# A change to a kernel

A Trainium2 kernel in raw Bass. Each change is traced through the code before it is run; then its result is given, and at the end why.

## The inputs

From the reference program:

~~~python
kernel_name = 'mk_adj_resnorm_d2_adj_r2_d1f286'
~~~

The reference program's inputs, by name, type and shape:

~~~text
x: float32 [128, 64, 256]
adj: bool [128, 64, 64]
L0_gnn_Wq: float32 [256, 256]
L0_gnn_bq: float32 [256]
L0_gnn_Wk: float32 [256, 256]
L0_gnn_bk: float32 [256]
L0_gnn_Wv: float32 [256, 256]
L0_gnn_bv: float32 [256]
L0_gnn_Wo: float32 [256, 256]
L0_gnn_bo: float32 [256]
L1_gnn_W: float32 [4, 256, 256]
L1_gnn_bW: float32 [4, 256]
L1_gnn_attn: float32 [4, 256, 256]
L1_gnn_A_w: float32 [256, 1024]
L1_gnn_fc_w: float32 [256, 256]
L1_gnn_g1_w: float32 [256, 256]
L1_gnn_g2_w: float32 [256, 256]
L1_gnn_gbias: float32 [256]
~~~

## The kernel

This version passes the check below. Parts that the changes do not touch are left out, as marked.

~~~python
import numpy as np
import concourse.bass as bass
from concourse import mybir
from contextlib import ExitStack
F32 = mybir.dt.float32
F32R = mybir.dt.float32r
BF16 = mybir.dt.bfloat16
U8 = mybir.dt.uint8
ACT = mybir.ActivationFunctionType
ALU = mybir.AluOpType
AX = mybir.AxisListType
GRAPHS, S, D = 128, 64, 256
P = 128
HEADS, HD = 8, 32
H2 = 4
NG = 8
NP = NG // 2
TOK = NG * S
GROUPS = GRAPHS // NG
DC = D // P
JB = HEADS // 2
KC = H2 * DC
# ... lines 23 to 25 left out
BANKS = 4
# ... lines 27 to 33 left out
def stage_kernel(nc, x, xT, adjS, adjT, masks, eye, wq, bq, wk, bk, wv, bv, wo, bo,
                 Wn, WT, bWrow, attn, AwT, fcn, fcT, g1T, g2T, gb, out):
    ctx = ExitStack()
    with ctx:
        def sem(name):
            return ctx.enter_context(nc.semaphore(name))
        place = [0]
        def at(name, shape, dt, offset):
            return nc.alloc_sbuf_tensor_at(name, shape, dt, offset=offset)
# ... lines 43 to 52 left out
        def sb(name, shape, dt=F32):
            return at(name, shape, dt, region(size(shape, dt)))
        def pair(name, shape):
            return sb(name + "_hi", shape, F32R), sb(name + "_lo", shape, F32R)
        Wq, Wk, Wv, Wo = (pair(n, [P, DC, D]) for n in ("wq", "wk", "wv", "wo"))
        Wt = pair("wt", [P, DC, H2 * D])
        G = pair("g", [P, DC, H2 * D])
        FF = pair("ff", [P, DC, 2 * D])
        Aw = pair("aw", [P, KC, D])
        G2 = pair("g2", [P, DC, D])
        U = pair("u", [P, DC, P])
        bias_q, bias_k, bias_v = (sb(n, [P, DC]) for n in ("bias_q", "bias_k", "bias_v"))
        r_bias = sb("r_bias", [P, KC])
# ... lines 66 to 72 stand in the diff
        eye2 = sb("eye2", [P, S])
        half = sb("half", [P, NP])
        r_x, r_qk, r_S, r_PT = region(8192), region(8192), region(8192), region(8192)
        r_T, r_Wh, r_gate, r_s = region(32768), region(16384), region(8192), region(8192)
        x_hi = at("x_hi", [P, DC, TOK], F32R, r_x)
        x_lo = at("x_lo", [P, DC, TOK], F32R, r_x + 4096)
# ... lines 79 to 93 left out
        Wh = at("Wh", [P, NP, H2 * D], F32, r_Wh)
        gate = at("gate", [P, NP, 2 * D], F32, r_gate)
# ... lines 96 to 102 left out
        adjS_u8 = sb("adjS_u8", [P, NG, S], U8)
        adj_or = sb("adj_or", [P, NG, S], BF16)
        mask_dyn = adj_or
        adjT_u8 = sb("adjT_u8", [P, NP, P], U8)
# ... lines 107 to 112 left out
        stats2 = sb("stats2", [P, NP, 6])
        mv2 = sb("mv2", [P, NP, 2])
        rstd2 = sb("rstd2", [P, NP])
        W_nat = at("W_nat", [P, DC, H2, D + 1], F32, r_T)
        attn_nat = at("attn_nat", [P, DC, H2, D], F32, r_T + 8256)
        M1 = at("M1", [P, DC, H2, D + 1], F32, r_T + 16448)
# ... lines 119 to 125 stand in the diff
        raw_A = at("raw_A", [P, KC, D], F32, r_Wh + 8192)
        raw_fc = at("raw_fc", [P, DC, D], F32, r_gate)
        raw_g2 = at("raw_g2", [P, DC, D], F32, r_gate + 2048)
        raw_m = at("raw_m", [P, JB - 1, S], F32, r_gate + 4096)
        assert base + place[0] <= nc.sbuf_usable_end, (base, place[0], nc.sbuf_usable_end)
        bankA = [ctx.enter_context(nc.psum_tensor(f"bankA{b}", [P, 512], F32)) for b in range(BANKS)]
# ... lines 132 to 143 stand in the diff
            sem(n) for n in ("max_ready", "exp_ready", "sum_ready", "den_ready", "probs_ready"))
# ... lines 145 to 151 stand in the diff
        e_ready, res_ready, stats2_ready, mv2_ready, var2_ready, rstd2_ready, out_ready = (
            sem(n) for n in ("e_ready", "res_ready", "stats2_ready", "mv2_ready", "var2_ready",
                             "rstd2_ready", "out_ready"))
        def spot(tiles, name):
            n = tiles.index(name)
            return n % BANKS, n // BANKS, len(tiles[n % BANKS::BANKS])
# ... lines 158 to 175 left out
        def filled(ins, which, name):
            ins.then_inc(FULL[which][spot(TILES[which], name)[0]], 1)
        def await_tile(eng, which, name, g):
            b, count = before(which, name, g)
            eng.wait_ge(FULL[which][b], count + 1)
            return BANK[which][b]
        def take(ins, which, name):
            ins.then_inc(TAKEN[which][spot(TILES[which], name)[0]], 1)
        def await_taken(eng, which, name, g):
# ... lines 185 to 192 stand in the diff
                    continue
# ... lines 194 to 200 stand in the diff
            for first in (("N", "x"), ("N", "qk"), ("setup", "g1 fc"), ("N", "v")):
                if first in run:
                    run[first](0)
            steps(0, None, True, run)
            steps(1, 0, True, run)
            with eng.Fori(2, GROUPS - 1) as i:
# ... lines 207 to 213 stand in the diff
        def of_graph(t, c, b):
            return t[:, c, :].rearrange("p (q b s) -> p q b s", q=NP, b=2)[:, :, b, :]
        block = ctx.enter_context(nc.Block())
        @block.sync
        def _(sp):
            def load(dst, src, s):
                sp.dma_start(dst, src).then_inc(s, 16)
            def xT_load(g):
                load(x_raw[:], xT[bass.ds(g, 1)].rearrange("o p c t -> (o p) c t"), xT_in)
            def adjS_load(g):
                for half_ in range(2):
# ... lines 225 to 248 stand in the diff
            load(raw_g2[:], g2T, late_in)
            def adjT_load(g):
                if not isinstance(g, int) or g > 0:
# ... lines 252 to 258 stand in the diff
            def next_loads(g):
                for c in range(DC):
                    for b in range(2):
                        await_taken(sp, "A", f"attn{c}{b}", g - 1)
                carried(sp)
                xT_load(g)
                sp.wait_ge(or_ready, g)
                carried(sp)
                adjS_load(g)
            def x_next(g):
                sp.wait_ge(h_ready, g * NP)
                carried(sp)
                x_load(g)
            def store(g):
                sp.wait_ge(out_ready, g * NP + NP)
                carried(sp)
                sp.dma_start(out[bass.ds(g, 1)].rearrange("o p t d -> t (o p) d"), res[:]).then_inc(stored, 16)
# ... lines 276 to 292 stand in the diff
            def product(out, a, b, asel, bsel, first, last):
                pe.matmul(out, asel(a[0]), bsel(b[1]), start=first, stop=False)
                pe.matmul(out, asel(a[1]), bsel(b[0]), start=False, stop=False)
                return pe.matmul(out, asel(a[0]), bsel(b[0]), start=False, stop=last)
            def dense(out, terms):
# ... lines 298 to 349 stand in the diff
                        p = 2 * t2 + q
                        ins = dense(bank_of("A", f"v{t2}")[:, q * D:q * D + D], [
                            ((x_hi, x_lo), Wv, lambda t, k=k: t[:, k, p * P:p * P + P], lambda t, k=k: t[:, k, :])
                            for k in range(DC)])
# ... lines 354 to 359 stand in the diff
                    pe.matmul(bank_of("A", f"score{j}")[:].rearrange("p (b t) -> p b t", b=NG), identb[:], m,
                              start=True, stop=False, skip_group_check=True)
                for n in ("q0", "q1", "k0", "k1"):
                    await_taken(pe, "A", n, g)
                for b in range(NG):
                    for c in range(DC):
                        for j in range(JB):
                            rows = slice(HD * j, HD * j + HD)
                            ins = pe.matmul(bank_of("A", f"score{j}")[c * S:c * S + S, b * S:b * S + S],
# ... lines 369 to 372 left out
            def probs_T(g):
                for j in range(JB):
                    pe.wait_ge(probs_ready, g * JB + (j + 1))
                    claim(pe, "A", f"probT{j}", g)
                    for p in range(NP):
                        ins = pe.transpose(bank_of("A", f"probT{j}")[:, p * P:p * P + P], probs[:, j, p * P:p * P + P], ident[:])
                    end(ins, "A", f"probT{j}")
            def attention(g):
                for j in range(JB):
                    await_taken(pe, "A", f"probT{j}", g)
                for t2 in range(2):
                    await_taken(pe, "A", f"v{t2}", g)
                for c in range(DC):
# ... lines 386 to 388 left out
                    for p in range(NP):
                        for j in range(JB):
                            for b in range(2):
                                ins = pe.matmul(bank_of("A", f"attn{c}{b}")[HD * j:HD * j + HD, p * S:p * S + S],
                                                v[b * S:b * S + S, p, c * P + HD * j:c * P + HD * j + HD],
                                                PT[b * S:b * S + S, j, p, c * S:c * S + S], start=True, stop=True)
# ... lines 395 to 400 stand in the diff
                for t2 in range(2):
                    claim(pe, "A", f"y{t2}", g)
                    for q in range(2):
                        p = 2 * t2 + q
                        ins = dense(bank_of("A", f"y{t2}")[:, q * D:q * D + D], [
                            ((at_hi, at_lo), Wo, lambda t, k=k: t[:, k, p * P:p * P + P], lambda t, k=k: t[:, k, :])
                            for k in range(DC)])
                    end(ins, "A", f"y{t2}")
            def transposed(src, which, names):
                for c in range(DC):
                    claim(pe, which, names[c], names[2])
                    for p in range(NP):
# ... lines 413 to 418 stand in the diff
                        ins = pe.matmul(bank[:, 0:D], fc_nat[:, oc, c * P:c * P + P], g1_raw[:, oc, :],
                                        start=oc == 0, stop=oc == DC - 1)
                    filled(ins, "A", f"hT{c}")
            def h_T(g):
# ... lines 423 to 428 stand in the diff
                end(dense(bank_of("B", "s")[:], [
                    (U, (hT_hi, hT_lo), lambda t, k=k: t[:, k, :], lambda t, k=k: t[:, k, :])
                    for k in range(DC)]), "B", "s")
                for n in range(KC):
                    claim(pe, "B", f"T{n}", g)
# ... lines 434 to 436 left out
            def W_h(g):
                for p in range(NP):
                    for name, w, off in (("WhL", Wt, 0), ("WhR", Wt, 2 * D), ("gate", FF, 0)):
                        claim(pe, "B", f"{name}{p}", g)
                        end(dense(bank_of("B", f"{name}{p}")[:], [
                            ((hT_hi, hT_lo), w, lambda t, k=k: t[:, k, p * P:p * P + P],
                             lambda t, k=k: t[:, k, off:off + 2 * D]) for k in range(DC)]), "B", f"{name}{p}")
            def adj_scores(g):
                for n in range(KC - BANKS, KC):
                    await_taken(pe, "B", f"T{n}", g)
# ... lines 447 to 451 left out
            def cat(g):
                for name in ("WhL2", "WhR2", "WhL3", "WhR3"):
                    await_taken(pe, "B", name, g)
                pe.wait_ge(A_ready, g * NP + NP)
                for n in range(KC):
                    claim(pe, "B", f"cat{n}", g)
                    for p in range(NP):
                        ins = pe.matmul(bank_of("B", f"cat{n}")[:, p * P:p * P + P], Wh[:, p, n * P:n * P + P],
                                        Abuf[:, p, n // DC, :], start=True, stop=True)
                    end(ins, "B", f"cat{n}")
            def h_a(g):
                for t2 in range(2):
                    claim(pe, "B", f"ha{t2}", g)
                    for q in range(2):
                        p = 2 * t2 + q
                        for k in range(KC):
                            if p == 0:
                                await_taken(pe, "B", f"cat{k}", g)
                            ins = product(bank_of("B", f"ha{t2}")[:, q * D:q * D + D], (cat_hi, cat_lo), Aw,
                                          lambda t: t[:, k, p * P:p * P + P], lambda t: t[:, k, :], k == 0, k == KC - 1)
                    end(ins, "B", f"ha{t2}")
            def ha_T(g):
                for t2 in range(2):
                    await_taken(pe, "B", f"ha{t2}", g)
                transposed(ha, "B", ("haT0", "haT1", g))
            def gate_z(g):
                for c in range(DC):
                    await_taken(pe, "B", f"haT{c}", g)
                for t2 in range(2):
                    claim(pe, "B", f"z{t2}", g)
                    for q in range(2):
                        p = 2 * t2 + q
                        ins = dense(bank_of("B", f"z{t2}")[:, q * D:q * D + D], [
# ... lines 485 to 508 stand in the diff
                        bank = await_tile(act, "A", f"{n}{c}", g)
                        take(act.activation(dst[:, c, :], bank[:], ACT.Identity, bias=bias[:, c:c + 1]),
                             "A", f"{n}{c}")
            def values(g):
                for t2 in range(2):
                    bank = await_tile(act, "A", f"v{t2}", g)
                    take(act.activation(v[:, 2 * t2:2 * t2 + 2, :], bank[:].rearrange("p (q d) -> p q d", q=2),
                                        ACT.Copy), "A", f"v{t2}")
            def exps(g):
                for j in range(JB):
                    await_taken(act, "A", f"score{j}", g)
                    act.activation(probs[:, j, :], probs[:, j, :], ACT.Exp, scale=SCALE).then_inc(exp_ready, 1)
            def probs_T(g):
                for j in range(JB):
                    bank = await_tile(act, "A", f"probT{j}", g)
                    take(act.activation(PT[:, j, :, :], bank[:].rearrange("p (q s) -> p q s", q=NP), ACT.Copy),
                         "A", f"probT{j}")
            def attention(g):
                for c in range(DC):
                    for b in range(2):
                        bank = await_tile(act, "A", f"attn{c}{b}", g)
                        act.activation(of_graph(at_hi, c, b), bank[:, 0:NP * S].rearrange("p (q s) -> p q s", q=NP),
                                       ACT.Identity, bias=bias_v[:, c:c + 1]).then_inc(at_hi_ready, 1)
            def h_T(g):
                for c in range(DC):
                    bank = await_tile(act, "A", f"hT{c}", g)
                    act.activation(hT_hi[:, c, :], bank[:], ACT.Copy).then_inc(hT_hi_ready, 1)
            def T_and_s(g):
                bank = await_tile(act, "B", "s", g)
                if not isinstance(g, int) or g > 0:
                    act.wait_ge(s_ready, g * H2)
                take(act.activation(s_row[:], bank[:], ACT.Identity, bias=s0[:, 0:1]), "B", "s")
                for n in range(KC):
# ... lines 542 to 547 stand in the diff
                    act.activation(Abuf[:, p, :, :], Abuf[:, p, :, :], ACT.Tanh).then_inc(tanh_ready, 1)
            def cat(g):
                for n in range(KC):
                    bank = await_tile(act, "B", f"cat{n}", g)
                    act.activation(cat_hi[:, n, :], bank[:], ACT.Relu).then_inc(cat_hi_ready, 1)
            def h_a(g):
                for t2 in range(2):
                    bank = await_tile(act, "B", f"ha{t2}", g)
                    take(act.activation(ha[:, 2 * t2:2 * t2 + 2, :], bank[:].rearrange("p (q d) -> p q d", q=2),
                                        ACT.Copy), "B", f"ha{t2}")
            def ha_T(g):
                for c in range(DC):
                    bank = await_tile(act, "B", f"haT{c}", g)
                    act.activation(haT_hi[:, c, :], bank[:], ACT.Copy).then_inc(haT_hi_ready, 1)
            def gate_z(g):
                for t2 in range(2):
# ... lines 564 to 615 stand in the diff
            def gate_weights(g):
# ... lines 617 to 629 stand in the diff
                    low(T_lo[:, n % DC, n // DC, :], bank_of("B", f"T{n}")[:], T_hi[:, n % DC, n // DC, :], "B",
                        f"T{n}", r_bias[:, n:n + 1])
            def softmax_and_Wh(A, B):
                def shift(j):
                    bank = await_tile(dve, "A", f"score{j}", A)
# ... lines 635 to 640 left out
                def total(j):
                    dve.wait_ge(exp_ready, A * JB + (j + 1))
                    dve.tensor_reduce(den[:, j, :], probs[:, j, :].rearrange("p (b t) -> p b t", b=NG), AX.X,
                                      ALU.add).then_inc(sum_ready, 1)
                    dve.wait_ge(sum_ready, A * JB + (j + 1))
# ... lines 646 to 657 stand in the diff
                dve.wait_ge(s_ready, g * H2 + H2)
                for p in range(NP):
                    bank = await_tile(dve, "B", f"adjscore{p}", g)
                    take(dve.tensor_tensor(Abuf[:, p, :, :], bank[:].rearrange("p (h n) -> p h n", h=H2),
                                           s_all[:, :, p * P:p * P + P], ALU.add), "B", f"adjscore{p}")
# ... lines 663 to 668 left out
            def cat_low(g):
                for n in range(KC):
                    dve.wait_ge(cat_hi_ready, g * KC + (n + 1))
                    low(cat_lo[:, n, :], bank_of("B", f"cat{n}")[:], cat_hi[:, n, :], "B", f"cat{n}", 0.0, ALU.max)
            def moments(g, src, stats, mv, stats_sem, mv_sem):
                for p in range(NP):
                    dve.bn_stats(stats[:, p, :], src[:, p, :]).then_inc(stats_sem, 1)
# ... lines 676 to 679 left out
            def residual(g):
                dve.wait_ge(xb_ready, g + 1)
                for t2 in range(2):
                    bank = await_tile(dve, "A", f"y{t2}", g)
                    part = y[:, 2 * t2:2 * t2 + 2, :]
                    take(dve.tensor_tensor(part, bank[:].rearrange("p (q d) -> p q d", q=2), part, ALU.add),
                         "A", f"y{t2}")
                for t2 in range(2):
                    await_taken(dve, "A", f"y{t2}", g)
                moments(g, y, stats1, mv1, stats1_ready, mv1_ready)
            def normed(g, dst, src, mv, rstd, rstd_sem, done_sem):
# ... lines 691 to 694 left out
            def h_a(g):
                for t2 in range(2):
                    part = slice(2 * t2, 2 * t2 + 2)
                    await_taken(dve, "B", f"ha{t2}", g)
                    dve.tensor_tensor(res[:, part, :], h[:, part, :], ha[:, part, :], ALU.add).then_inc(g_ready, 1)
# ... lines 700 to 707 left out
                    low(hT_lo[:, c, :], bank_of("A", f"hT{c}")[:], hT_hi[:, c, :], "A", f"hT{c}")
            def ha_T(g):
                for c in range(DC):
# ... lines 711 to 721 stand in the diff
                    dve.wait_ge(gate_tanh, g * 2 + (t2 + 1))
                    dve.scalar_tensor_tensor(out=gate[:, part, 0:D], in0=gate[:, part, D:2 * D], scalar=1.0,
                                             in1=gate[:, part, 0:D], op0=ALU.add, op1=ALU.mult).then_inc(e_ready, 1)
                for t2 in range(2):
                    part = slice(2 * t2, 2 * t2 + 2)
                    dve.wait_ge(e_ready, g * 2 + (t2 + 1))
                    dve.scalar_tensor_tensor(out=res[:, part, :], in0=gate[:, part, 0:D], scalar=0.5,
                                             in1=res[:, part, :], op0=ALU.mult, op1=ALU.add).then_inc(res_ready, 1)
# ... lines 730 to 744 stand in the diff
                pool.wait_ge(or_ready, g + 1)
                carried(pool)
                pool.tensor_scalar(adj_or[:], adj_or[:], NEG, -NEG, ALU.mult, ALU.add).then_inc(mask_ready, 1)
            def s_spread(g):
                await_taken(pool, "B", "s", g)
                if not isinstance(g, int) or g > 0:
                    pool.wait_ge(stored, g * 16)
                for hh in range(H2):
                    carried(pool)
# ... lines 754 to 759 stand in the diff
                for j in range(JB):
                    pool.wait_ge(den_ready, g * JB + (j + 1))
                    view = probs[:, j, :].rearrange("p (b t) -> p b t", b=NG)
                    pool.tensor_tensor(view, view, den[:, j, :].unsqueeze(2).to_broadcast([P, NG, S]), ALU.mult) \
                        .then_inc(probs_ready, 1)
            def adj_masked(g):
                pool.wait_ge(adjT_in, g * 32 + 32)
                carried(pool)
                pool.tensor_copy(adjT_bf[:], adjT_u8[:]).then_inc(edges_ready, 1)
                pool.wait_ge(edges_ready, g + 1)
                for p in range(NP):
                    pool.wait_ge(tanh_ready, g * NP + (p + 1))
                    pool.tensor_tensor(Abuf[:, p, :, :], Abuf[:, p, :, :],
                                       adjT_bf[:, p:p + 1, :].to_broadcast([P, H2, P]), ALU.mult).then_inc(A_ready, 1)
            def root(g, mv, rstd, mv_sem, var_sem, rstd_sem):
                pool.wait_ge(mv_sem, g * NP + NP)
                carried(pool)
# ... lines 777 to 786 stand in the diff
    a = {k: np.asarray(t) for k, t in inputs.items()}
    x, adj = a["x"], a["adj"]
    def by_chunk(w):
# ... lines 790 to 831 left out
~~~

## The check

Each version is built for the chip and then run in the instruction-level simulator with its race detector on. The run must end, and the outputs must be finite and agree with the reference within bounds. A version can fail by a data race, a semaphore race, a deadlock, NaN or inf, wrong values, a read of memory that it has not written, or a refusal by the build. The simulator fills memory that was never written with NaN and refuses most reads of bytes that still belong to an earlier tile. The race detector takes semaphore waits and drains, with what follows from them, as order. Queue order serves between TensorE's matmuls and transposes, except in the row-tile case below; on another engine it does not order a compute instruction's write after an earlier compute instruction's read, whatever the distance. It also counts as data races, when nothing orders them, two engines on one PSUM bank and 32-partition quadrant, reads included; two matmuls from different row tiles of one tiling mode into one bank and quadrant; and two Pool instructions in which different Q7 cores both read or both write the same 16 partitions, the cores being counted from each operand's start partition. A wait on an engine's compute instruction covers its earlier compute instructions. Most reads of SBUF or PSUM bytes last written under another tensor's name are refused, padding included.

## Change 1, to the kernel above

~~~diff
--- before.py
+++ after.py
@@ -66,7 +66,7 @@
         s0 = sb("s0", [P, 1])
         bW_all = sb("bW_all", [P, H2 * D])
         bo_all = sb("bo_all", [P, D])
-        gb_all = sb("gb_all", [P, 2 * D])
+        gb_all = sb("gb_all", [P, D])
         ident = sb("ident", [P, P])
         identb = sb("identb", [P, P], BF16)
         mask_static = sb("mask_static", [P, JB - 1, S], BF16)
@@ -119,7 +119,7 @@
         fc_nat = at("fc_nat", [P, DC, D], F32, r_T + 24704)
         g1_raw = at("g1_raw", [P, DC, D], F32, r_T + 26752)
         b_diag = at("b_diag", [P, DC, H2, P], F32, r_s)
-        u_cols = at("u_cols", [P, DC, P], F32, r_PT + 4096)
+        u_cols = at("u_cols", [P, DC, P], F32, r_T + 28800)
         raw_q, raw_k, raw_v, raw_o = (at(n, [P, DC, D], F32, r_S + 2048 * i)
                                       for i, n in enumerate(("raw_q", "raw_k", "raw_v", "raw_o")))
         raw_W = at("raw_W", [P, DC, H2 * D], F32, r_Wh)
@@ -132,12 +132,14 @@
         bankB = [ctx.enter_context(nc.psum_tensor(f"bankB{b}", [P, 512], F32)) for b in range(BANKS)]
         fullA, takenA, fullB, takenB = ([sem(f"{n}{b}") for b in range(BANKS)]
                                         for n in ("fullA", "takenA", "fullB", "takenB"))
-        early_in, nat_in, late_in, const_in = (sem(n) for n in ("early_in", "nat_in", "late_in", "const_in"))
+        early_in = [sem(f"early_in{n}") for n in range(4)]
+        nat_in, late_in, const_in, gate_in, rows_in = (
+            sem(n) for n in ("nat_in", "late_in", "const_in", "gate_in", "rows_in"))
         xT_in, x_in, adjS_in, adjT_in, stored = (sem(n) for n in ("xT_in", "x_in", "adjS_in", "adjT_in", "stored"))
         early_hi, late_hi, weights_ready, zeroed, prod_full, prod_read, b_placed, consts_ready = (
             sem(n) for n in ("early_hi", "late_hi", "weights_ready", "zeroed", "prod_full", "prod_read",
                              "b_placed", "consts_ready"))
-        hi_placed, U_placed, U_hi = (sem(n) for n in ("hi_placed", "U_placed", "U_hi"))
+        G_hi, FF_hi, U_placed, U_hi = (sem(n) for n in ("G_hi", "FF_hi", "U_placed", "U_hi"))
         x_hi_ready, x_ready, or_ready, mask_ready, xb_ready = (
             sem(n) for n in ("x_hi_ready", "x_ready", "or_ready", "mask_ready", "xb_ready"))
         max_ready, exp_ready, sum_ready, den_ready, probs_ready = (
@@ -145,7 +147,7 @@
         at_hi_ready, stats1_ready, mv1_ready, var1_ready, rstd1_ready, h_ready, hT_hi_ready = (
             sem(n) for n in ("at_hi_ready", "stats1_ready", "mv1_ready", "var1_ready", "rstd1_ready",
                              "h_ready", "hT_hi_ready"))
-        edges_ready = sem("edges_ready")
+        edges_ready, edges_zeroed, gate_biased = sem("edges_ready"), sem("edges_zeroed"), sem("gate_biased")
         s_ready, T_hi_ready, tanh_ready, A_ready, cat_hi_ready, haT_hi_ready, g_ready, gate_tanh = (
             sem(n) for n in ("s_ready", "T_hi_ready", "tanh_ready", "A_ready", "cat_hi_ready",
                              "haT_hi_ready", "g_ready", "gate_tanh"))
@@ -185,8 +187,9 @@
             b, count = before(which, name, g)
             eng.wait_ge(TAKEN[which][b], count + 1)
         def steps(A, B, more, run):
-            for stage, step in (("B", "T"), ("AB", "softmax"), ("A", "score"), ("B", "Wh"), ("A", "probT"),
-                                ("B", "adjscore"), ("A", "attn"), ("B", "cat"), ("N", "x"), ("A", "y"),
+            for stage, step in (("B", "T"), ("L", "norm"), ("B", "s"), ("AB", "softmax"), ("A", "score"), ("S", "products"),
+                                ("B", "Wh"), ("A", "probT"),
+                                ("B", "adjscore"), ("A", "attn"), ("S", "late"), ("B", "cat"), ("N", "x"), ("A", "y"),
                                 ("B", "ha"), ("N", "qk"), ("A", "hT"), ("B", "haT"), ("N", "v"),
                                 ("B", "z")):
                 if (stage, step) not in run:
@@ -194,7 +197,8 @@
                 if stage == "AB":
                     run[stage, step](A, B)
                     continue
-                g = A if stage == "A" else B if stage == "B" else (A + 1 if more else None)
+                g = {"A": A, "B": B, "N": A + 1 if more else None, "S": 0 if B is None and more else None,
+                     "L": None if B is None or (isinstance(B, int) and B == 0) else B - 1}[stage]
                 if g is not None:
                     run[stage, step](g)
         def whole(eng, run):
@@ -207,7 +211,9 @@
                 steps(i, i - 1, True, run)
             steps(GROUPS - 1, GROUPS - 2, False, run)
             steps(None, GROUPS - 1, False, run)
-        CONSTS = 10
+            if ("L", "norm") in run:
+                run["L", "norm"](GROUPS - 1)
+        CONSTS = 7
         passed = sem("passed")
         def carried(eng):
             eng.sem_inc(passed, 1)
@@ -225,24 +231,24 @@
                     load(adjS_u8[half_ * S:half_ * S + S], adjS[bass.ds(g, 1)].rearrange("o s b t -> (o s) b t"), adjS_in)
             def x_load(g):
                 load(y[:], x[bass.ds(g, 1)].rearrange("o p t d -> t (o p) d"), x_in)
-            load(raw_q[:], wq, early_in)
-            load(raw_k[:], wk, early_in)
-            load(raw_v[:], wv, early_in)
-            load(raw_o[:], wo, early_in)
+            load(raw_q[:], wq, early_in[0])
             xT_load(0)
-            load(W_nat[:], Wn, nat_in)
-            load(attn_nat[:], attn, nat_in)
-            load(fc_nat[:], fcn, nat_in)
-            load(g1_raw[:], g1T, nat_in)
+            load(raw_k[:], wk, early_in[1])
             for dst, src in ((bias_q, bq), (bias_k, bk), (bias_v, bv), (ident, eye)):
                 load(dst[:], src, const_in)
             load(raw_m[:], masks, const_in)
             for half_ in range(2):
                 load(eye2[half_ * S:half_ * S + S], eye[0:S, 0:S], const_in)
-            for dst, src, n in ((bW_all[:], bWrow, H2 * D), (bo_all[:], bo, D), (gb_all[:, D:2 * D], gb, D)):
-                load(dst, src.to_broadcast([P, n]), const_in)
+            load(fc_nat[:], fcn, gate_in)
+            load(g1_raw[:], g1T, gate_in)
+            load(raw_v[:], wv, early_in[2])
             adjS_load(0)
+            load(raw_o[:], wo, early_in[3])
+            load(W_nat[:], Wn, nat_in)
+            load(attn_nat[:], attn, nat_in)
             x_load(0)
+            for dst, src, n in ((bo_all, bo, D), (bW_all, bWrow, H2 * D), (gb_all, gb, D)):
+                load(dst[:], src.to_broadcast([P, n]), rows_in)
             load(raw_W[:], WT, late_in)
             load(raw_A[:], AwT, late_in)
             load(raw_fc[:], fcT, late_in)
@@ -252,7 +258,7 @@
                     sp.wait_ge(A_ready, g * NP)
                     carried(sp)
                 else:
-                    sp.wait_ge(zeroed, 1)
+                    sp.wait_ge(edges_zeroed, 1)
                 for b in range(2):
                     load(adjT_u8[b * S:b * S + S, :, b * S:b * S + S],
                          adjT[bass.ds(g, 1), :, b].rearrange("o m p n -> (o m) p n"), adjT_in)
@@ -276,17 +282,18 @@
             def turn(A, B, more):
                 if B is not None:
                     adjT_load(B)
+                    if not isinstance(B, int) or B > 0:
+                        store(B - 1)
                 if more:
                     next_loads(A + 1)
                     x_next(A + 1)
-                if B is not None:
-                    store(B)
             turn(0, None, True)
             turn(1, 0, True)
             with sp.Fori(2, GROUPS - 1) as i:
                 turn(i, i - 1, True)
             turn(GROUPS - 1, GROUPS - 2, False)
             turn(None, GROUPS - 1, False)
+            store(GROUPS - 1)
             sp.wait_ge(stored, 16 * GROUPS)
         @block.tensor
         def _(pe):
@@ -298,52 +305,55 @@
                 for n, (a, b, asel, bsel) in enumerate(terms):
                     ins = product(out, a, b, asel, bsel, n == 0, n == len(terms) - 1)
                 return ins
-            pe.wait_ge(nat_in, 16 * 4)
-            done = 0
-            for hh in range(H2):
-                for pc in range(DC):
-                    if done >= BANKS:
-                        pe.wait_ge(prod_read, done - BANKS + 1)
-                    for oc in range(DC):
-                        ins = pe.matmul(bankB[done % BANKS][:, 0:D + 1], attn_nat[:, oc, hh, pc * P:pc * P + P],
-                                        W_nat[:, oc, hh, :], start=oc == 0, stop=oc == DC - 1)
-                    ins.then_inc(prod_full, 1)
-                    done += 1
-            for hh in range(H2):
-                for dc in range(DC):
-                    pe.wait_ge(prod_read, max(done - BANKS + 1, DC * hh + DC))
+            done = [0]
+            def products(g):
+                pe.wait_ge(nat_in, 16 * 2)
+                def bank():
+                    if done[0] >= BANKS:
+                        pe.wait_ge(prod_read, done[0] - BANKS + 1)
+                    done[0] += 1
+                    return bankB[(done[0] - 1) % BANKS]
+                for hh in range(H2):
                     for pc in range(DC):
-                        ins = pe.matmul(bankB[done % BANKS][:, 0:D + 1], M1[:, pc, hh, dc * P:dc * P + P],
-                                        W_nat[:, pc, hh, :], start=pc == 0, stop=pc == DC - 1)
-                    ins.then_inc(prod_full, 1)
-                    done += 1
-            pe.wait_ge(prod_read, done - BANKS + 1)
-            for n in range(KC):
-                for pc in range(DC):
-                    ins = pe.matmul(bankB[done % BANKS][:, n:n + 1], W_nat[:, pc, n // DC, (n % DC) * P:(n % DC) * P + P],
-                                    M1[:, pc, n // DC, D:D + 1], start=pc == 0, stop=pc == DC - 1)
-            ins.then_inc(prod_full, 1)
-            done += 1
-            pe.wait_ge(prod_read, done - BANKS + 1)
-            pe.wait_ge(b_placed, H2)
-            for n in range(H2 * DC):
-                ins = pe.matmul(bankB[done % BANKS][:, 0:1], b_diag[:, n % DC, n // DC, :], M1[:, n % DC, n // DC, D:D + 1],
-                                start=n == 0, stop=n == H2 * DC - 1)
-            ins.then_inc(prod_full, 1)
-            done += 1
-            pe.wait_ge(prod_read, done)
-            pe.wait_ge(weights_ready, 9)
-            pe.wait_ge(consts_ready, 2)
+                        to = bank()
+                        for oc in range(DC):
+                            ins = pe.matmul(to[:, 0:D + 1], attn_nat[:, oc, hh, pc * P:pc * P + P],
+                                            W_nat[:, oc, hh, :], start=oc == 0, stop=oc == DC - 1)
+                        ins.then_inc(prod_full, 1)
+                for hh in range(H2):
+                    for dc in range(DC):
+                        to = bank()
+                        pe.wait_ge(prod_read, DC * hh + DC)
+                        for pc in range(DC):
+                            ins = pe.matmul(to[:, 0:D + 1], M1[:, pc, hh, dc * P:dc * P + P],
+                                            W_nat[:, pc, hh, :], start=pc == 0, stop=pc == DC - 1)
+                        ins.then_inc(prod_full, 1)
+                to = bank()
+                for n in range(KC):
+                    for pc in range(DC):
+                        ins = pe.matmul(to[:, n:n + 1], W_nat[:, pc, n // DC, (n % DC) * P:(n % DC) * P + P],
+                                        M1[:, pc, n // DC, D:D + 1], start=pc == 0, stop=pc == DC - 1)
+                ins.then_inc(prod_full, 1)
+                to = bank()
+                pe.wait_ge(b_placed, H2)
+                for n in range(H2 * DC):
+                    ins = pe.matmul(to[:, 0:1], b_diag[:, n % DC, n // DC, :], M1[:, n % DC, n // DC, D:D + 1],
+                                    start=n == 0, stop=n == H2 * DC - 1)
+                ins.then_inc(prod_full, 1)
             end = filled
             def qk(g):
                 pe.wait_ge(x_ready, g + 1)
-                for n, w in (("q", Wq), ("k", Wk)):
+                for i, (n, w) in enumerate((("q", Wq), ("k", Wk))):
+                    if isinstance(g, int) and g == 0:
+                        pe.wait_ge(weights_ready, i + 1)
                     for c in range(DC):
                         claim(pe, "A", f"{n}{c}", g)
                         end(dense(bank_of("A", f"{n}{c}")[:], [
                             (w, (x_hi, x_lo), lambda t, k=k: t[:, k, c * P:c * P + P], lambda t, k=k: t[:, k, :])
                             for k in range(DC)]), "A", f"{n}{c}")
             def values(g):
+                if isinstance(g, int) and g == 0:
+                    pe.wait_ge(weights_ready, 3)
                 for t2 in range(2):
                     claim(pe, "A", f"v{t2}", g)
                     for q in range(2):
@@ -354,6 +364,8 @@
                     end(ins, "A", f"v{t2}")
             def scores(g):
                 pe.wait_ge(mask_ready, g + 1)
+                if isinstance(g, int) and g == 0:
+                    pe.wait_ge(consts_ready, 3)
                 for j in range(JB):
                     claim(pe, "A", f"score{j}", g)
                     m = mask_dyn[:] if j == JB - 1 else mask_static[:, j:j + 1, :].to_broadcast([P, NG, S])
@@ -395,6 +407,8 @@
                                 if p == NP - 1 and j == JB - 1:
                                     end(ins, "A", f"attn{c}{b}")
             def project(g):
+                if isinstance(g, int) and g == 0:
+                    pe.wait_ge(weights_ready, 4)
                 for c in range(DC):
                     for b in range(2):
                         await_taken(pe, "A", f"attn{c}{b}", g)
@@ -413,6 +427,7 @@
                         ins = pe.transpose(bank_of(which, names[c])[:, p * P:p * P + P], src[:, p, c * P:c * P + P], ident[:])
                     end(ins, which, names[c])
             def gate_weights(g):
+                pe.wait_ge(gate_in, 16 * 2)
                 for c in range(DC):
                     bank = claim(pe, "A", f"hT{c}", -1)
                     for oc in range(DC):
@@ -423,6 +438,9 @@
                 pe.wait_ge(h_ready, g * NP + NP)
                 transposed(h, "A", ("hT0", "hT1", g))
             def T_and_s(g):
+                if isinstance(g, int) and g == 0:
+                    pe.wait_ge(prod_read, done[0])
+                    pe.wait_ge(weights_ready, 9)
                 for c in range(DC):
                     await_taken(pe, "A", f"hT{c}", g)
                 claim(pe, "B", "s", g)
@@ -485,24 +503,28 @@
                             ((haT_hi, haT_lo), G2, lambda t, k=k: t[:, k, p * P:p * P + P], lambda t, k=k: t[:, k, :])
                             for k in range(DC)])
                     end(ins, "B", f"z{t2}")
-            whole(pe, {("setup", "g1 fc"): gate_weights, ("N", "qk"): qk, ("N", "v"): values, ("A", "score"): scores, ("A", "probT"): probs_T,
+            whole(pe, {("setup", "g1 fc"): gate_weights, ("S", "products"): products, ("N", "qk"): qk, ("N", "v"): values, ("A", "score"): scores, ("A", "probT"): probs_T,
                        ("A", "attn"): attention, ("A", "y"): project, ("A", "hT"): h_T, ("B", "T"): T_and_s,
                        ("B", "Wh"): W_h, ("B", "adjscore"): adj_scores, ("B", "cat"): cat, ("B", "ha"): h_a,
                        ("B", "haT"): ha_T, ("B", "z"): gate_z})
         @block.scalar
         def _(act):
-            act.wait_ge(early_in, 16 * 4)
-            for w, raw in ((Wq, raw_q), (Wk, raw_k), (Wv, raw_v), (Wo, raw_o)):
-                act.activation(w[0][:], raw[:], ACT.Copy).then_inc(early_hi, 1)
-            act.wait_ge(const_in, 16 * CONSTS)
-            act.activation(identb[:], ident[:], ACT.Copy).then_inc(consts_ready, 1)
-            act.activation(mask_static[:], raw_m[:], ACT.Copy).then_inc(consts_ready, 1)
-            act.wait_ge(late_in, 16 * 4)
-            for w, raw in ((Wt[0][:], raw_W), (Aw[0][:], raw_A), (FF[0][:, :, 0:D], raw_fc), (G2[0][:], raw_g2)):
-                act.activation(w, raw[:], ACT.Copy).then_inc(late_hi, 1)
             def x_split(g):
                 act.wait_ge(xT_in, g * 16 + 16)
                 act.activation(x_hi[:], x_raw[:], ACT.Copy).then_inc(x_hi_ready, 1)
+            for n, (w, raw) in enumerate(((Wq, raw_q), (Wk, raw_k), (Wv, raw_v), (Wo, raw_o))):
+                act.wait_ge(early_in[n], 16)
+                act.activation(w[0][:], raw[:], ACT.Copy).then_inc(early_hi, 1)
+                if n == 0:
+                    x_split(0)
+                if n == 1:
+                    act.wait_ge(const_in, 16 * CONSTS)
+                    act.activation(identb[:], ident[:], ACT.Copy).then_inc(consts_ready, 1)
+                    act.activation(mask_static[:], raw_m[:], ACT.Copy).then_inc(consts_ready, 1)
+            def late(g):
+                act.wait_ge(late_in, 16 * 4)
+                for w, raw in ((Wt[0][:], raw_W), (Aw[0][:], raw_A), (FF[0][:, :, 0:D], raw_fc), (G2[0][:], raw_g2)):
+                    act.activation(w, raw[:], ACT.Copy).then_inc(late_hi, 1)
             def qk(g):
                 for n, dst, bias in (("q", qT, bias_q), ("k", kT, bias_k)):
                     for c in range(DC):
@@ -542,6 +564,10 @@
                     bank = await_tile(act, "B", f"T{n}", g)
                     act.activation(T_hi[:, n % DC, n // DC, :], bank[:], ACT.Identity, bias=r_bias[:, n:n + 1]) \
                        .then_inc(T_hi_ready, 1)
+            def W_h(g):
+                for p in range(NP):
+                    bank = await_tile(act, "B", f"gate{p}", g)
+                    take(act.activation(gate[:, p, :], bank[:], ACT.Copy), "B", f"gate{p}")
             def adj_scores(g):
                 for p in range(NP):
                     await_taken(act, "B", f"adjscore{p}", g)
@@ -564,52 +590,59 @@
                     await_taken(act, "B", f"z{t2}", g)
                     part = gate[:, 2 * t2:2 * t2 + 2, D:2 * D]
                     act.activation(part, part, ACT.Tanh, scale=0.5).then_inc(gate_tanh, 1)
-            whole(act, {("N", "x"): x_split, ("N", "qk"): qk, ("N", "v"): values, ("A", "score"): exps,
+            def later_x_split(g):
+                if not isinstance(g, int) or g > 0:
+                    x_split(g)
+            whole(act, {("N", "x"): later_x_split, ("S", "late"): late, ("N", "qk"): qk, ("N", "v"): values, ("A", "score"): exps,
                         ("A", "probT"): probs_T, ("A", "attn"): attention, ("A", "hT"): h_T,
-                        ("B", "T"): T_and_s, ("B", "adjscore"): adj_scores, ("B", "cat"): cat,
+                        ("B", "T"): T_and_s, ("B", "Wh"): W_h, ("B", "adjscore"): adj_scores, ("B", "cat"): cat,
                         ("B", "ha"): h_a, ("B", "haT"): ha_T, ("B", "z"): gate_z})
         @block.vector
         def _(dve):
+            def mask(g):
+                if isinstance(g, int) and g == 0:
+                    dve.wait_ge(const_in, 16 * CONSTS)
+                dve.wait_ge(adjS_in, g * 32 + 32)
+                dve.tensor_tensor(adj_or[:], adjS_u8[:], eye2[:, 0:S].unsqueeze(1).to_broadcast([P, NG, S]),
+                                  ALU.max).then_inc(or_ready, 1)
             dve.memset(b_diag[:], 0.0).then_inc(zeroed, 1)
             dve.memset(u_cols[:], 0.0).then_inc(zeroed, 1)
-            dve.memset(gb_all[:, 0:D], 0.0).then_inc(zeroed, 1)
-            dve.wait_ge(zeroed, 4)
-            dve.wait_ge(nat_in, 16 * 4)
-            for hh in range(H2):
-                dve.tensor_copy(b_diag[:, :, hh, 32 * hh:32 * hh + 1], W_nat[:, :, hh, D:D + 1]).then_inc(b_placed, 1)
-            done = 0
-            def product_out():
-                dve.wait_ge(prod_full, done + 1)
-                return bankB[done % BANKS]
-            for n in range(H2 * DC):
-                dve.tensor_copy(M1[:, n % DC, n // DC, :], product_out()[:, 0:D + 1]).then_inc(prod_read, 1)
-                done += 1
-            for n in range(H2 * DC):
-                hh, dc = n // DC, n % DC
-                bank = product_out()
-                part = slice(hh * D, hh * D + D)
-                dve.tensor_copy(u_cols[:, dc, 32 * hh:32 * hh + 1], bank[:, D:D + 1]).then_inc(U_placed, 1)
-                dve.tensor_copy(G[0][:, dc, part], bank[:, 0:D]).then_inc(hi_placed, 1)
-                dve.wait_ge(hi_placed, n + 1)
-                dve.tensor_tensor(G[1][:, dc, part], bank[:, 0:D], G[0][:, dc, part].bitcast(F32), ALU.subtract) \
-                   .then_inc(prod_read, 1)
-                done += 1
-            dve.tensor_copy(r_bias[:], product_out()[:, 0:KC]).then_inc(prod_read, 1)
-            done += 1
-            dve.tensor_copy(s0[:], product_out()[:, 0:1]).then_inc(prod_read, 1)
-            done += 1
-            dve.wait_ge(U_placed, H2 * DC)
-            dve.tensor_copy(U[0][:], u_cols[:]).then_inc(U_hi, 1)
-            dve.wait_ge(U_hi, 1)
-            dve.tensor_tensor(U[1][:], u_cols[:], U[0][:].bitcast(F32), ALU.subtract).then_inc(weights_ready, 1)
             for n, (w, raw) in enumerate(((Wq, raw_q), (Wk, raw_k), (Wv, raw_v), (Wo, raw_o))):
                 dve.wait_ge(early_hi, n + 1)
                 dve.tensor_tensor(w[1][:], raw[:], w[0][:].bitcast(F32), ALU.subtract).then_inc(weights_ready, 1)
-            for n, (w, raw) in enumerate(((Wt, raw_W), (Aw, raw_A), (FF, raw_fc), (G2, raw_g2))):
-                dve.wait_ge(late_hi, n + 1)
-                hi, lo = (t[:, :, 0:D] if w is FF else t[:] for t in w)
-                dve.tensor_tensor(lo, raw[:], hi.bitcast(F32), ALU.subtract).then_inc(weights_ready, 1)
-            dve.wait_ge(const_in, 16 * CONSTS)
+            def products(g):
+                dve.wait_ge(zeroed, 2)
+                dve.wait_ge(nat_in, 16 * 2)
+                for hh in range(H2):
+                    dve.tensor_copy(b_diag[:, :, hh, 32 * hh:32 * hh + 1], W_nat[:, :, hh, D:D + 1]).then_inc(b_placed, 1)
+                done = [0]
+                def product_out():
+                    done[0] += 1
+                    dve.wait_ge(prod_full, done[0])
+                    return bankB[(done[0] - 1) % BANKS]
+                for n in range(H2 * DC):
+                    dve.tensor_copy(M1[:, n % DC, n // DC, :], product_out()[:, 0:D + 1]).then_inc(prod_read, 1)
+                for n in range(H2 * DC):
+                    hh, dc = n // DC, n % DC
+                    bank = product_out()
+                    part = slice(hh * D, hh * D + D)
+                    dve.tensor_copy(u_cols[:, dc, 32 * hh:32 * hh + 1], bank[:, D:D + 1]).then_inc(U_placed, 1)
+                    dve.tensor_copy(G[0][:, dc, part], bank[:, 0:D]).then_inc(G_hi, 1)
+                    dve.wait_ge(G_hi, n + 1)
+                    dve.tensor_tensor(G[1][:, dc, part], bank[:, 0:D], G[0][:, dc, part].bitcast(F32), ALU.subtract) \
+                       .then_inc(prod_read, 1)
+                dve.tensor_copy(r_bias[:], product_out()[:, 0:KC]).then_inc(prod_read, 1)
+                dve.tensor_copy(s0[:], product_out()[:, 0:1]).then_inc(prod_read, 1)
+                dve.wait_ge(U_placed, H2 * DC)
+                dve.tensor_copy(U[0][:], u_cols[:]).then_inc(U_hi, 1)
+                dve.wait_ge(U_hi, 1)
+                dve.tensor_tensor(U[1][:], u_cols[:], U[0][:].bitcast(F32), ALU.subtract).then_inc(weights_ready, 1)
+            def late(g):
+                for n, (w, raw) in enumerate(((Wt, raw_W), (Aw, raw_A), (FF, raw_fc), (G2, raw_g2))):
+                    dve.wait_ge(late_hi, n + 1)
+                    hi, lo = (t[:, :, 0:D] if w is FF else t[:] for t in w)
+                    dve.tensor_tensor(lo, raw[:], hi.bitcast(F32), ALU.subtract).then_inc(weights_ready, 1)
+                dve.wait_ge(rows_in, 16 * 3)
             def low(out, bank, hi, which, name, bias=0.0, op=ALU.add):
                 take(dve.scalar_tensor_tensor(out=out, in0=bank, scalar=bias, in1=hi.bitcast(F32), op0=op,
                                               op1=ALU.subtract), which, name)
@@ -617,13 +650,9 @@
                 for c in range(DC):
                     bank = await_tile(dve, "A", f"hT{c}", -1)
                     hi, lo = (t[:, c, D:2 * D] for t in FF)
-                    dve.tensor_copy(hi, bank[:, 0:D]).then_inc(hi_placed, 1)
-                    dve.wait_ge(hi_placed, H2 * DC + c + 1)
+                    dve.tensor_copy(hi, bank[:, 0:D]).then_inc(FF_hi, 1)
+                    dve.wait_ge(FF_hi, c + 1)
                     low(lo, bank[:, 0:D], hi, "A", f"hT{c}")
-            def mask(g):
-                dve.wait_ge(adjS_in, g * 32 + 32)
-                dve.tensor_tensor(adj_or[:], adjS_u8[:], eye2[:, 0:S].unsqueeze(1).to_broadcast([P, NG, S]),
-                                  ALU.max).then_inc(or_ready, 1)
             def T_low(g):
                 for n in range(KC):
                     dve.wait_ge(T_hi_ready, g * KC + (n + 1))
@@ -646,12 +675,11 @@
                     dve.reciprocal(den[:, j, :], den[:, j, :]).then_inc(den_ready, 1)
                 def Wh_out(p):
                     for name, dst, bias in (("WhL", Wh[:, p, 0:2 * D], bW_all[:, 0:2 * D]),
-                                            ("WhR", Wh[:, p, 2 * D:4 * D], bW_all[:, 2 * D:4 * D]),
-                                            ("gate", gate[:, p, :], gb_all[:])):
+                                            ("WhR", Wh[:, p, 2 * D:4 * D], bW_all[:, 2 * D:4 * D])):
                         bank = await_tile(dve, "B", f"{name}{p}", B)
                         take(dve.tensor_tensor(dst, bank[:], bias, ALU.add), "B", f"{name}{p}")
-                for f, n in ((shift, 0), (shift, 1), (Wh_out, 0), (shift, 2), (total, 0), (shift, 3), (total, 1),
-                             (Wh_out, 1), (total, 2), (total, 3), (Wh_out, 2), (Wh_out, 3)):
+                for f, n in ((shift, 0), (shift, 1), (Wh_out, 0), (shift, 2), (total, 0), (shift, 3),
+                             (Wh_out, 1), (total, 1), (total, 2), (Wh_out, 2), (total, 3), (Wh_out, 3)):
                     if (B if f is Wh_out else A) is not None:
                         f(n)
             def adj_scores(g):
@@ -711,11 +739,13 @@
                     dve.wait_ge(haT_hi_ready, g * DC + (c + 1))
                     low(haT_lo[:, c, :], bank_of("B", f"haT{c}")[:], haT_hi[:, c, :], "B", f"haT{c}")
             def gate_z(g):
+                dve.wait_ge(gate_biased, g + 1)
                 for t2 in range(2):
                     bank = await_tile(dve, "B", f"z{t2}", g)
                     part = gate[:, 2 * t2:2 * t2 + 2, D:2 * D]
                     take(dve.tensor_tensor(part, bank[:].rearrange("p (q d) -> p q d", q=2), part, ALU.add),
                          "B", f"z{t2}")
+            def norm(g):
                 dve.wait_ge(g_ready, g * 4 + 4)
                 for t2 in range(2):
                     part = slice(2 * t2, 2 * t2 + 2)
@@ -730,15 +760,15 @@
                 dve.wait_ge(res_ready, g * 2 + 2)
                 moments(g, res, stats2, mv2, stats2_ready, mv2_ready)
                 normed(g, res, res, mv2, rstd2, rstd2_ready, out_ready)
-            whole(dve, {("setup", "g1 fc"): gate_weights, ("N", "x"): mask, ("B", "T"): T_low, ("AB", "softmax"): softmax_and_Wh,
+            whole(dve, {("setup", "g1 fc"): gate_weights, ("S", "products"): products, ("S", "late"): late,
+                        ("L", "norm"): norm, ("N", "x"): mask, ("B", "T"): T_low, ("AB", "softmax"): softmax_and_Wh,
                         ("B", "adjscore"): adj_scores, ("A", "attn"): attention, ("B", "cat"): cat_low,
                         ("A", "y"): residual, ("B", "ha"): h_a, ("A", "hT"): h_T, ("B", "haT"): ha_T,
                         ("B", "z"): gate_z})
         @block.gpsimd
         def _(pool):
             pool.memset(half[:], -0.5).then_inc(consts_ready, 1)
-            pool.memset(adjT_u8[:], 0.0).then_inc(zeroed, 1)
-            pool.wait_ge(const_in, 16 * CONSTS)
+            pool.memset(adjT_u8[:], 0.0).then_inc(edges_zeroed, 1)
             def x_low(g):
                 pool.wait_ge(x_hi_ready, g + 1)
                 pool.tensor_tensor(x_lo[:], x_raw[:], x_hi[:].bitcast(F32), ALU.subtract).then_inc(x_ready, 1)
@@ -754,6 +784,8 @@
                     pool.partition_broadcast(s_all[:, hh, :], s_row[32 * hh:32 * hh + 1, :]).then_inc(s_ready, 1)
                     pool.wait_ge(s_ready, g * H2 + (hh + 1))
             def probs_scaled(g):
+                if isinstance(g, int) and g == 0:
+                    pool.wait_ge(rows_in, 16 * 3)
                 pool.wait_ge(x_in, g * 16 + 16)
                 pool.tensor_tensor(y[:], y[:], bo_all[:, 0:D].unsqueeze(1).to_broadcast([P, NP, D]), ALU.add) \
                     .then_inc(xb_ready, 1)
@@ -777,10 +809,18 @@
                 pool.tensor_scalar(rstd[:], mv[:, :, 1], EPS, None, ALU.add).then_inc(var_sem, 1)
                 pool.wait_ge(var_sem, g + 1)
                 pool.tensor_tensor(rstd[:], rstd[:], half[:], ALU.pow).then_inc(rstd_sem, 1)
-            whole(pool, {("N", "x"): x_low, ("B", "T"): s_spread, ("A", "score"): probs_scaled,
+            def gate_bias(g):
+                if isinstance(g, int) and g == 0:
+                    pool.wait_ge(rows_in, 16 * 3)
+                for p in range(NP):
+                    await_taken(pool, "B", f"gate{p}", g)
+                part = gate[:, :, D:2 * D]
+                pool.tensor_tensor(part, part, gb_all[:].unsqueeze(1).to_broadcast([P, NP, D]), ALU.add) \
+                    .then_inc(gate_biased, 1)
+            whole(pool, {("B", "cat"): gate_bias,("N", "x"): x_low, ("B", "s"): s_spread, ("A", "score"): probs_scaled,
                          ("B", "adjscore"): adj_masked,
                          ("A", "y"): lambda g: root(g, mv1, rstd1, mv1_ready, var1_ready, rstd1_ready),
-                         ("B", "z"): lambda g: root(g, mv2, rstd2, mv2_ready, var2_ready, rstd2_ready)})
+                         ("L", "norm"): lambda g: root(g, mv2, rstd2, mv2_ready, var2_ready, rstd2_ready)})
 def kernel(**inputs):
     import concourse.bacc as _bacc
     from concourse.bass_utils import run_bass_kernel_spmd as _run
~~~

### Trace

1. Hunks in order.
- `gb_all` shrinks to `[P, D]`. `u_cols` moves from `r_PT + 4096` to `r_T + 28800`.
- `early_in` becomes four semaphores. `gate_in`, `rows_in`, `G_hi`, `FF_hi`, `edges_zeroed` and `gate_biased` are new.
- `steps` gains `("L", "norm")`, `("B", "s")`, `("S", "products")` and `("S", "late")`. "L" runs on graph B-1, and a last `norm(GROUPS - 1)` follows the final turn. `CONSTS` is 7.
- Sync: loads are reordered, and `store(B - 1)` moves into the following turn.
- PE: the products move into turn 0, and weight waits are spread over the first uses.
- ACT: the early splits interleave with `x_split(0)`. A new `W_h` copies bank `gate{p}` into `gate[:, p, :]`.
- DVE: products and late become steps, `Wh_out` loses its gate part, and `gate_z` is cut so that its tail becomes `norm`, one turn later.
- Pool: `gate_bias` is new, `s_spread` moves to "s", and the second `root` moves to "L".

2. Space and overlays. `g1_raw` takes 26752 to 28800 in r_T. `u_cols` is 2·128·4 = 1024 bytes, 28800 to 29824, under 32768. T tiles overwrite it only after PE's `pe.wait_ge(weights_ready, 9)` in `T_and_s(0)`, and the U[1] subtraction is one of those nine (4 early, 1 U, 4 late). That order reaches DVE's own later write through PE and `T_hi_ready`.

3. Load counts. const: 4 + 1 + 2 = 7. gate: fc_nat and g1_raw, 2. nat: W_nat and attn_nat, 2. rows: 3. late: 4. Every wait asks for the full total, so partial DMA increments satisfy none early. `zeroed` now has two DVE memsets and is waited at 2, and Sync uses `edges_zeroed`. These agree.

4. Does start-up deadlock? On PE turn 0 runs score, products, probT. DVE runs softmax, products, attn, late. Products need `nat_in`, DVE's M1 copies and `b_placed`. DVE reaches them after `total(3)`, which needs ACT's exps, which need only DVE's shifts. `prod_read` waits trail by BANKS, and M1 reads wait `DC * hh + DC`. ACT's `late` needs only loads. No cycle shows.

5. Early weights. DVE increments `weights_ready` in the order q, k, v, o. PE waits 1, 2, 3, then 4 in `project`. DVE's mask follows these on its queue, and `or_ready`, then `mask_ready`, precede the scores. So even the raw_o subtraction is covered before any score tile fills. That serves whatever reuses r_S after the scores.

6. Is the constants wait enough for raw_fc, raw_g2 and raw_m, which lie in r_gate, now that ACT writes gate? ACT's first `W_h(0)` waits for PE's gate0. PE has by then waited for `weights_ready` 9, and the scores for `consts_ready` 3. The earlier reads are ordered before that write.

7. `res` and the store. In turn (A, B) Sync issues `store(B - 1)` after `adjT_load(B)`. The store waits for `out_ready`, produced by `norm(B-1)`. Pool's `s_spread(B)` waits `stored` at `g * 16` and follows its own root. DVE's `adj_scores(B)` waits `s_ready`, and `h_a(B)` comes later. So the next write of `res` is behind the store. No circular wait appears.

8. `gate` used to be written by DVE in `Wh_out`. Now ACT writes it:
`take(act.activation(gate[:, p, :], bank[:], ACT.Copy), "B", f"gate{p}")`.
`norm(g)` still reads and writes it: `out=gate[:, part, 0:D], in0=gate[:, part, D:2 * D]`, and then `in0=gate[:, part, 0:D]`. With norm delayed, `norm(B-1)` runs on DVE in B's turn, after `T_low(B)`. What orders ACT's `W_h(B)` behind it?

9. Middle turn, A = 5, B = 4. ACT's step order is T, score, Wh. `exps(5)` does `await_taken(act, "A", f"score{j}", g)`. The score tiles are taken in DVE's `softmax_and_Wh`, which stands after `norm(3)` in DVE's queue. The body of `shift` is partly left out, but its await and DVE's role are printed. A wait on an engine's compute instruction covers its earlier compute instructions, so ACT's gate write follows norm here.

10. Turn (1, 0): "L" is None, so no norm conflicts. The turns from (2, 1) up to (15, 14) are like step 9.

11. Last turn, `steps(None, GROUPS - 1, False, run)`: A = None, B = 15, L = 14. ACT has no exps. Its sequence is `T_and_s(15)` and then directly `W_h(15)`, whose first wait is for gate0 full.
- PE runs `T_and_s(15)` and `W_h(15)`. Per p it claims WhL, WhR and gate. With four banks in rotation, gate0's previous tenant is four tiles back. WhL0 and WhR0 are one and two back, and before them stand the T tiles.
- With the order of use s, T0 to T7, WhL0, WhR0, gate0, these have indices 0, 1 to 8, 9, 10, 11. gate0 sits in bank 3 after T6 (index 7), WhL0 follows T4, and WhR0 follows T5. The tile list itself is left out, but PE's claims follow this order.
- T6 is taken by `T_low(15)` on DVE, an instruction earlier than `norm(14)`. A wait on it covers nothing after it.

12. Could another ACT wait close the gap? In `T_and_s(15)`, `act.wait_ge(s_ready, g * H2)` asks for 60, which is `s_spread(14)`, a turn earlier. The s and T tiles come from PE, whose printed waits there are for hT takes and earlier B takes. None is produced after `norm(14)`. `s_spread(15)` does wait for the store of 14, but ACT does not wait for that before gate0.

13. So ACT's write of `gate[:, 0, :]` for graph 15 is unordered with DVE's `norm(14)` on `gate[:, 0:2, ...]`. The Trainium skill's architecture page says engines run in parallel and synchronize only through semaphores. For gate1 (index 14, bank 2) the previous tenant is WhR0, taken by `Wh_out(0)` after norm, so only p = 0 is exposed.

14. Remaining places. `gate_bias` is legal for Pool, being all SBUF, and waits on all four gate takes. `gate_z` waits `gate_biased`. DVE's `h_a` waits on ha takes, which follow the gate takes on ACT. `FF_hi` and `G_hi` count from one and match. `rows_in` is waited before each use of `bo_all`, `bW_all` and `gb_all`.

15. Weighing. Only one fault shows: the final turn lacks the score wait that orders ACT's gate copy after the delayed norm. The bytes overlap and no chain connects the two, so a data race is forecast. Wrong values would be only a consequence on some timings. The remaining doubt lies in the left-out claim and tile-list lines.

Verdict before the run: it fails with a data race (chance of passing: 12 in 100).

### Result

The version failed with a data race.

~~~text
RaceCondition: Single-core race (core 0)
WRITE(gate_100) without proper synchronization with prior op READ(gate_100) which is DVE instruction #1421, but this WRITE is only synchronized with DVE instructions through #1417.
Prior Instruction I-4333 : DVE TensorScalarPtr wait:S[e_ready]>=29 out=[dt.float32@res_103_set:[[1024, 128], [1, 512]]] in=[dt.float32@gate_100_set:[[2048, 128], [512, 2], [1, 256]], 0.5, dt.float32@res_103_set:[[1024, 128], [1, 512]]] op0=AluOpType.mult reverse0=False op1=AluOpType.add reverse1=False apply_transpose=False is_tensor_scalar_addr=False is_scalar_tensor_tensor=True is_tensor_tensor_scan=False negate_second_output=False  update:S[res_ready]++1
Current Instruction I-3522 : ACT Activation wait:S[fullB3]>=138 out=[dt.float32@gate_100_set:[[2048, 128], [1, 512]]] in=[dt.float32@bankB3_set:[[512, 128], [1, 512]], 0, 1, 0] func=ActivationFunctionType.Copy  update:S[takenB3]++1
~~~

## Trying a fix

Steps 11 to 13 found this: fullB3>=138 and takenB3 mark ACT's gate0 copy of graph 15, and e_ready>=29 (14 * 2 + 1) marks the read in norm(14), DVE #1421, beyond #1417. The ACT copy has to wait for the res_ready increments.

~~~diff
--- before.py
+++ after.py
@@ -566,4 +566,6 @@
                        .then_inc(T_hi_ready, 1)
             def W_h(g):
+                if not isinstance(g, int) or g > 0:
+                    act.wait_ge(res_ready, g * 2)
                 for p in range(NP):
                     bank = await_tile(act, "B", f"gate{p}", g)
~~~

Each norm adds two to res_ready, so g * 2 covers the last gate read of the previous graph, 30 for graph 15. DVE itself waits for those counts before its next increments. The norm needs only the previous turn's tanh and the T copies ahead of W_h on ACT, so no cycle appears. A second fault in the last turn remains possible but looks unlikely. Chance of passing: 88 in 100.

The patched version passed the check.

The run confirms the cure; the patched version was not run on a chip. Turns with `exps` already had this order, so the wait gives up no overlap there. In the last turn it holds back ACT's `gate0` copy, and with it whatever waits for that copy, such as PE's later tile in bank 3. A wait before PE's gate0 matmuls would also serve, but would hold them back too. The forecast's "only the previous turn's tanh and the T copies" omits the `ha` copies behind `g_ready`; they too precede `W_h` on ACT.

## Why change 1 failed

The deciding rule, that engines order only through semaphores, comes from a skill page and agrees with the runs. Before the change DVE made both accesses, and its printed `dve.wait_ge(res_ready, g * 2 + 2)` in the previous graph's tail ordered them. On a chip ACT could overwrite `gate` before DVE has read it, so the harm is real though timing-dependent (not run).

The trace in hindsight. Steps 11 to 13 decided it. One slip stands in step 11: "WhL0 and WhR0 are one and two back" is swapped; by its own indices WhL0 (9) is two back from 11 and WhR0 (10) one back. The result does not depend on it. Other numbers recount: 7 constants, 60 for `s_ready`, gate1 at index 14 behind WhR0, only p = 0 exposed.

Step 9 rested on the partly unseen `shift` body, step 11 on the left-out tile list and claim. The count of 138 on bank 3, 15·9+2+1, fits `gate0` as third tile of nine there, which bears out its place in the tile list; the body of `claim` stays unprinted. The patched version passed with the one wait added, so the check shows no second fault.

To carry over. When a buffer's writer or reader moves to another engine or another turn, look for the wait that orders the two in every kind of turn, the peeled first and last ones included, since a step that carries it in the middle may be absent there.
